# A change to a kernel

A Trainium2 kernel in Tile. Each change is traced through the code before it is run; then its result is given, and at the end why.

## The inputs

From the reference program:

~~~python
kernel_name = 'mk_perceiver_d4_seqx_r4_d57b8e'
~~~

The reference program's inputs, by name, type and shape:

~~~text
x: float32 [1, 128, 256]
ctx_1024: float32 [1, 12544, 256]
fside_SxS2_0: float32 [128, 12544]
fside_BxS2_0: float32 [1, 12544]
mask_BxS2_ik0: int32 [1, 12544]
mask_Bx1x1xS2_fk0: float32 [1, 1, 1, 12544]
L0_xattn_q_w: float32 [256, 256]
L0_xattn_q_b: float32 [256]
L0_xattn_k_w: float32 [256, 256]
L0_xattn_k_b: float32 [256]
L0_xattn_v_w: float32 [256, 256]
L0_xattn_v_b: float32 [256]
L0_attn_Wq: float32 [256, 256]
L0_attn_bq: float32 [256]
L0_attn_Wk: float32 [256, 256]
L0_attn_bk: float32 [256]
L0_attn_Wv: float32 [256, 256]
L0_attn_bv: float32 [256]
L0_ffn_Wg: float32 [256, 16]
L0_ffn_bg: float32 [16]
L0_ffn_w1: float32 [16, 256, 256]
L0_ffn_b1: float32 [16, 1]
L0_ffn_w2: float32 [16, 256, 256]
L0_ffn_b2: float32 [16, 1]
L0_ffn_w3: float32 [16, 256, 256]
L0_ffn_b3: float32 [16, 1]
L1_xattn_Wk: float32 [256, 256]
L1_xattn_bk: float32 [256]
L1_xattn_Wv: float32 [256, 256]
L1_xattn_bv: float32 [256]
L1_xattn_Wq: float32 [256, 256]
L1_xattn_bq: float32 [256]
L1_xattn_Wo: float32 [256, 256]
L1_xattn_bo: float32 [256]
L1_attn_Wq: float32 [256, 256]
L1_attn_Wk: float32 [256, 256]
L1_attn_Wv: float32 [256, 256]
L1_attn_Wb: float32 [256, 4]
L1_attn_conv_q_w: float32 [256, 4]
L1_attn_conv_k_w: float32 [256, 4]
L1_attn_conv_v_w: float32 [256, 4]
L1_attn_ms_w3: float32 [256, 3]
L1_attn_ms_w15: float32 [256, 15]
L1_attn_ms_w31: float32 [256, 31]
L1_attn_kernel_mix_w: float32 [192, 64]
L1_attn_channel_mixer_w: float32 [256, 256]
L1_attn_fusion_w1: float32 [268, 512]
L1_attn_fusion_b1: float32 [512]
L1_attn_fusion_w2: float32 [512, 12]
L1_attn_fusion_b2: float32 [12]
L1_attn_o_norm_w: float32 [64]
L1_attn_Wo: float32 [256, 256]
L1_ffn_gate_w: float32 [256, 8]
L1_ffn_w1: float32 [8, 256, 512]
L1_ffn_b1: float32 [8, 512]
L1_ffn_ln1_g: float32 [8, 512]
L1_ffn_ln1_b: float32 [8, 512]
L1_ffn_w2: float32 [8, 512, 256]
L1_ffn_b2: float32 [8, 256]
L1_ffn_ln_g: float32 [256]
L1_ffn_ln_b: float32 [256]
L2_xattn_wq: float32 [256, 256]
L2_xattn_bq: float32 [256]
L2_xattn_wk: float32 [256, 256]
L2_xattn_bk: float32 [256]
L2_xattn_wv: float32 [256, 256]
L2_xattn_bv: float32 [256]
L2_xattn_wo: float32 [256, 256]
L2_xattn_bo: float32 [256]
L2_attn_W: float32 [256, 768]
L2_ffn_w1: float32 [256, 1024]
L2_ffn_b1: float32 [1024]
L2_ffn_w2: float32 [1024, 256]
L2_ffn_b2: float32 [256]
L3_xattn_Wq: float32 [256, 256]
L3_xattn_bq: float32 [256]
L3_xattn_Wk: float32 [256, 256]
L3_xattn_bk: float32 [256]
L3_xattn_Wv: float32 [256, 256]
L3_xattn_bv: float32 [256]
L3_xattn_Wo: float32 [256, 256]
L3_xattn_bo: float32 [256]
L3_attn_ln_w: float32 [256]
L3_attn_ln_b: float32 [256]
L3_attn_w_qkv: float32 [768, 256]
L3_attn_w_out: float32 [256, 256]
L3_ffn_centroids: float32 [8, 256]
L3_ffn_ln_g: float32 [8, 256]
L3_ffn_ln_b: float32 [8, 256]
L3_ffn_w1: float32 [8, 1024, 256]
L3_ffn_b1: float32 [8, 1024]
L3_ffn_w2: float32 [8, 256, 1024]
L3_ffn_b2: float32 [8, 256]
~~~

## The kernel

This version passes the check below. Parts that the changes do not touch are left out, as marked.

~~~python
import math
from contextlib import ExitStack
import numpy as np
import concourse.bass as bass
import concourse.tile as tile
from concourse import mybir
from concourse._compat import with_exitstack
F32 = mybir.dt.float32
I32 = mybir.dt.int32
AF = mybir.ActivationFunctionType
ALU = mybir.AluOpType
AX = mybir.AxisListType
PSUM = bass.MemoryType.PSUM
DRAM = bass.MemoryType.DRAM
P = 128
D = 256
S2 = 12544
NKT = S2 // P
SB = 1024
ST = 512
NSB = -(-S2 // SB)
NST = -(-S2 // ST)
CROSS = ("l0x", "l1x", "l2x", "l3x")
# ... lines 24 to 33 left out
    ("l2x_qb", 4), ("l2x_kb", 2), ("l2f_b1", 8),
    ("l3x_qb", 4), ("l3x_kb", 2), ("l3a_w", 2), ("l3a_b", 2),
    ("l3f_c", 16), ("l3f_g", 16), ("l3f_b", 16), ("l3f_b1", 64), ("l3f_b2", 256),
]
ROWS = [
    ("l0x_vb", 256), ("l0a_vb", 256), ("l0f_b1", 16), ("l0f_b2", 16), ("l0f_b3", 16),
    ("l1x_vb", 256), ("l1x_ob", 256), ("l1a_fb2", 12), ("l1a_on", 64),
    ("l1f_lg", 256), ("l1f_lb", 256), ("l2x_vb", 256), ("l2x_ob", 256), ("l2f_b2", 256),
    ("l3x_vb", 256), ("l3x_ob", 256),
]
CONSTS = [("ident", 128), ("add_ge", 128), ("one_ge", 128), ("one_lt", 128), ("window", 128),
          ("cos", 64), ("sin", 64)]
def _offsets(table):
    out, at = {}, 0
    for name, n in table:
        out[name] = (at, n)
        at += n
    return out, at
COL_AT, NCOL = _offsets(COLS)
ROW_AT, NROW = _offsets(ROWS)
CONST_AT, NCONST = _offsets(CONSTS)
def _gelu_kinks():
    at = [0.25 * i for i in range(17)]
    even = [0.5 * a * math.erf(a / math.sqrt(2.0)) for a in at]
    slope = [(even[i + 1] - even[i]) / 0.25 for i in range(16)]
    return [(at[i], slope[i] - (slope[i - 1] if i else 0.0)) for i in range(16)]
class Net:
    def __init__(self, ctx, tc, io):
        self.tc, self.nc, self.io = tc, tc.nc, io
        nc = self.nc
        cp = ctx.enter_context(tc.tile_pool(name="const", bufs=1))
        self.small = ctx.enter_context(tc.tile_pool(name="small", bufs=2))
        self.xp = ctx.enter_context(tc.tile_pool(name="x", bufs=2))
# ... lines 67 to 73 stand in the diff
        self.cst = cp.tile([P, NCONST], F32, name="cst", tag="cst")
        nc.sync.dma_start(out=self.cst, in_=io["cst"])
        self.cols = cp.tile([P, NCOL], F32, name="cols", tag="cols")
        nc.scalar.dma_start(out=self.cols, in_=io["cols"])
        self.rows = cp.tile([P, NROW], F32, name="rows", tag="rows")
        nc.gpsimd.dma_start(out=self.rows, in_=io["rows"].to_broadcast([P, NROW]))
        self.eps = {}
        for e in (EPS, 1e-6):
            t = cp.tile([P, 1], F32, name=f"eps{len(self.eps)}", tag=f"eps{len(self.eps)}")
            nc.vector.memset(t, e)
            self.eps[e] = t
# ... lines 85 to 90 stand in the diff
    def col(self, name):
        at, n = COL_AT[name]
        return self.cols[:, at : at + n]
    def row(self, name):
        at, n = ROW_AT[name]
        return self.rows[:, at : at + n]
    def one(self, name):
        if self.every:
            self.count += 1
            if self.count % self.every == 0:
# ... lines 101 to 120 stand in the diff
                vx = self.dp.tile([4, P, n // P, 68], F32, name=f"{name}_vx{b}",
                                  tag=f"{name}_vx{b}")
                self.kx[name, b], self.vx[name, b] = kx, vx
# ... lines 124 to 130 stand in the diff
        name, b, n, row, kx = self.blocks[at]
        nc, s = self.nc, b * SB
        if b == 0:
            w = self.bp.tile([P, 1024], F32, name=f"{name}_kvw", tag="kvw", bufs=2)
            nc.sync.dma_start(out=w, in_=self.io[f"w_{name}_kv"])
            self.kvw[name] = w
        c = self.bp.tile([P, 2, SB], F32, name=f"{name}_c{b}", tag="ctx", bufs=2)
        nc.sync.dma_start(out=c[:, :, :n],
                          in_=self.io["ctxT"][:, s : s + n].rearrange("(c p) k -> p c k", p=P))
        self.ctx[name, b] = c
        for i, src in enumerate((self.io["ones"], row)):
            nc.gpsimd.dma_start(out=kx[:, i, :], in_=src[:, s : s + n].to_broadcast([16, n]))
    def project(self, at, name, b, n, kx, vx):
        nc = self.nc
        s = b * SB
        t = {}
        def keys(half, a, m, last):
# ... lines 148 to 154 stand in the diff
            ps = self.bank(f"{name}_k{half}_{s + a}")
            self.mm(ps[:, :m], [wk[:, c, half * P : (half + 1) * P] for c in range(2)],
                    [self.ctx[name, b][:, c, a : a + m] for c in range(2)])
            nc.scalar.activation(t["k"][:, a : a + m], ps[:, :m], AF.Identity,
                                 bias=self.col(f"{name}_kb")[:, half : half + 1])
            if last:
                for h in range(8):
# ... lines 162 to 167 stand in the diff
                ones = t["v"].rearrange("p g a (j e) -> p (g a j) e", e=17)
                nc.gpsimd.memset(ones[:, :, 16:17], 1.0)
            ps = self.bank(f"{name}_v{s // P + a}")
            for i in range(2):
                self.mm(ps.rearrange("p (g i f) -> p g i f", g=4, i=2)[:, :, i, :],
                        [self.ctx[name, b][:, c, (a + i) * P : (a + i + 1) * P] for c in range(2)],
                        [wv[:, c, :].rearrange("p (g f) -> p g f", g=4) for c in range(2)])
            out = t["v"][:, :, a % 4 : a % 4 + 2, :].rearrange("p g a (j e) -> p g (a j) e", e=17)
            src = ps.rearrange("p (g j e) -> p g j e", g=4, e=16)
            if self.side:
                nc.scalar.copy(out[:, :, :, 0:16], src)
            else:
                nc.vector.tensor_copy(out[:, :, :, 0:16], src)
            if last or a % 4 == 2:
                lo = a // 4 * 4
                nc.gpsimd.dma_start(
                    out=vx[:, :, lo : a + 2, :].rearrange("g p a e -> p g (a e)"),
                    in_=t["v"][:, :, : a + 2 - lo, :].rearrange("p g a e -> p g (a e)"))
        out = []
# ... lines 187 to 195 stand in the diff
        while self.loaded < min(len(self.plan), at + 2):
            name, i = self.plan[self.loaded]
            src = self.io[name] if i is None else self.io[name][i]
            t = self.wp.tile([P, WT], F32, name=f"w{self.loaded}", tag="w")
            self.nc.gpsimd.dma_start(out=t[:, : src.shape[1]], in_=src)
            self.tiles[self.plan[self.loaded]] = t
            self.loaded += 1
        return self.tiles.pop(key)
    def rstd(self, var, eps, n, name):
        nc = self.nc
        s = self.small.tile([P, n], F32, name=f"{name}_s", tag=f"sd{n}")
        nc.scalar.activation(s, var, AF.Sqrt, bias=self.eps[eps])
        r = self.small.tile([P, n], F32, name=f"{name}_r", tag=f"rs{n}")
        nc.vector.reciprocal(r, s)
        return r
    def norm(self, out, x, name):
        nc = self.nc
        st = self.small.tile([P, nc.vector.BN_STATS_DIM], F32, name=f"{name}_st", tag="bnst")
        nc.vector.bn_stats(out=st, in_=x)
        mv = self.small.tile([P, nc.vector.BN_AGGR_DIM], F32, name=f"{name}_mv", tag="bnmv")
        nc.vector.bn_aggr(out=mv, in_=st)
        r = self.rstd(mv[:, 1:2], EPS, 1, name)
        nc.vector.tensor_scalar(out=out, in0=x, scalar1=mv[:, 0:1], scalar2=r,
                                op0=ALU.subtract, op1=ALU.mult)
    def transposed(self, pool, src, name, tag=None):
        nc = self.nc
        n = src.shape[1] // P
        out = pool.tile([P, n, P], F32, name=f"{name}T", tag=tag or f"{name}T")
        for at in range(0, n, 4):
            m = min(4, n - at)
            ps = self.one(f"{name}T_ps{at}")
            for j in range(m):
                nc.tensor.transpose(ps[:, j * P : (j + 1) * P],
                                    src[:, (at + j) * P : (at + j + 1) * P], self.ident)
# ... lines 230 to 233 left out
        xn = pool.tile([P, D], F32, name=f"{name}_xn", tag="xn")
        self.norm(xn, self.x, name)
        return xn, self.transposed(pool, xn, f"{name}_xn", tag="xnT")
    def mm(self, out, lhs, rhs):
        for i, (a, b) in enumerate(zip(lhs, rhs, strict=True)):
            self.nc.tensor.matmul(out, a, b, start=(i == 0), stop=(i == len(lhs) - 1))
    def softmax(self, pool, s, n, name, scale=1.0):
        nc = self.nc
        p, _, m = s.shape
        mx = self.small.tile([P, n], F32, name=f"{name}_mx", tag=f"smx{n}")[:p]
        nc.vector.tensor_reduce(out=mx, in_=s, axis=AX.X, op=ALU.max)
        nc.vector.tensor_tensor(out=s, in0=s, in1=mx.unsqueeze(2).to_broadcast([p, n, m]),
                                op=ALU.subtract)
        nc.scalar.activation(s, s, AF.Exp, scale=scale)
        sm = self.small.tile([P, n], F32, name=f"{name}_sm", tag=f"ssm{n}")[:p]
        nc.vector.tensor_reduce(out=sm, in_=s, axis=AX.X, op=ALU.add)
        rs = self.small.tile([P, n], F32, name=f"{name}_rs", tag=f"srs{n}")[:p]
        nc.vector.reciprocal(rs, sm)
        nc.vector.tensor_tensor(out=s, in0=s, in1=rs.unsqueeze(2).to_broadcast([p, n, m]),
                                op=ALU.mult)
    def first_max(self, pool, v, name):
        nc = self.nc
        mx = self.small.tile([P, 1], F32, name=f"{name}_m", tag="fm_m")
        nc.vector.tensor_reduce(out=mx, in_=v, axis=AX.X, op=ALU.max)
        order = self.small.tile([P, 8], F32, name=f"{name}_o", tag="fm_o")
        nc.vector.scalar_tensor_tensor(out=order, in0=v, scalar=mx, in1=self.rank8,
                                       op0=ALU.is_equal, op1=ALU.mult)
        nc.vector.tensor_reduce(out=mx, in_=order, axis=AX.X, op=ALU.max)
        hot = self.small.tile([P, 8], F32, name=f"{name}_h", tag=f"{name}_h")
        nc.vector.tensor_scalar(out=hot, in0=order, scalar1=mx, scalar2=None, op0=ALU.is_equal)
        return hot
    def add_to_x(self, parts, name):
        for i, part in enumerate(parts):
# ... lines 267 to 277 stand in the diff
            ep = es.enter_context(tc.tile_pool(name=f"{name}_e", bufs=2))
            w = self.weight((f"w_{name}", None))
            wq = w[:, 0:1024].rearrange("p (c f) -> p c f", c=2)
            wo = w[:, 1024:1536].rearrange("p (c f) -> p c f", c=2)
            xn, xnT = self.normed(pool, name)
            ps = self.bank(f"{name}_q")
            for g in range(4):
                self.mm(ps[:, g * P : (g + 1) * P], [wq[:, c, g * P : (g + 1) * P] for c in range(2)],
                        [xnT[:, c, :] for c in range(2)])
            qb = []
            for g in range(4):
                q = pool.tile([P, P], F32, name=f"{name}_qb{g}", tag=f"qb{g}")
                nc.vector.tensor_scalar(out=q, in0=ps[:, g * P : (g + 1) * P],
                                        scalar1=self.col(f"{name}_qb")[:, g : g + 1],
                                        scalar2=0.25, op0=ALU.add, op1=ALU.mult)
                qb.append(q)
            zero = pool.tile([1, P], F32, name=f"{name}_zero", tag="zero")
            nc.gpsimd.memset(zero, 0.0)
            lows = []
            for i in range(2):
                low = pool.tile([P, P], F32, name=f"{name}_low{i}", tag=f"low{i}")
                nc.gpsimd.memset(low, 0.0)
                lows.append(low)
            o = pool.tile([P, D], F32, name=f"{name}_o", tag="o")
            kt, vt, ft, gt, mxs, es_, acc = {}, {}, {}, {}, {}, {}, {}
            def fetch_k(k):
                g, i = divmod(k, NST)
                if g > 3:
                    return
# ... lines 307 to 313 stand in the diff
                        nc.sync.dma_start(out=t[32 * j : 32 * j + 18, :n],
                                          in_=self.kx[name, b][4 * g + j])
                    kt[g, b] = t
                if side:
                    f = ep.tile([P, ST], F32, name=f"{name}_f{k}", tag="f", bufs=3)
                    nc.sync.dma_start(out=f[:, :m], in_=self.io["fside"][:, s : s + m])
                    ft[k] = f
            def fetch_v(k):
                g, i = divmod(k, NST)
                if g > 3 or k < 0:
                    return
                s, m = i * ST, min(ST, S2 - i * ST)
# ... lines 326 to 331 stand in the diff
                if side:
                    f = ep.tile([P, ST // P, P], F32, name=f"{name}_g{k}", tag="ft", bufs=3)
                    nc.sync.dma_start(
# ... lines 335 to 361 stand in the diff
                    nc.vector.tensor_scalar(
                        out=lows[g % 2].rearrange("p (j r) -> p j r", r=32)[:, :, 0], in0=mx,
                        scalar1=-1.0, scalar2=None, op0=ALU.mult)
            def lower(g):
# ... lines 366 to 392 stand in the diff
                if i == 0:
                    acc[g] = self.psa.tile([P, 512], F32, name=f"{name}_acc{g}", tag="acc")
                    nc.tensor.matmul(acc[g][:, :P], zero, self.cst[0:1, :P], start=True,
                                     stop=False, skip_group_check=True)
                v, at, e = vt[g, s // SB], (s % SB) // P, es_.pop(k)
                for a in range(m // P):
                    for j in range(4):
                        nc.tensor.matmul(acc[g][32 * j : 32 * j + 17, :P],
                                         v[:, at + a, 17 * j : 17 * j + 17],
                                         e[:, j, a * P : (a + 1) * P], start=False,
                                         stop=(s // P + a == NKT - 1), skip_group_check=True)
                if i == NST - 1:
                    t = self.small.tile([P, P], F32, name=f"{name}_at{g}", tag="at")
                    nc.vector.tensor_copy(t, acc[g][:, :P])
                    acc[g] = t
            def finish(g):
                ps = self.bank(f"{name}_ot{g}")
                nc.tensor.transpose(ps[:, :P], acc[g], self.ident)
                oh = ps[:, :P].rearrange("p (h d) -> p h d", h=4)
                den = self.small.tile([P, 4], F32, name=f"{name}_dn{g}", tag="den")
                nc.vector.reciprocal(den, oh[:, :, 16])
                ov = o[:, g * 64 : (g + 1) * 64]
                nc.vector.tensor_tensor(out=ov.rearrange("p (h d) -> p h d", h=4),
# ... lines 416 to 443 stand in the diff
            nc.vector.tensor_tensor(out=o, in0=o, in1=self.row(f"{name}_vb"), op=ALU.add)
            self.every, self.side = 1, False
            if not project:
                self.add_to_x([o], name)
                return
            oT = self.transposed(pool, o, f"{name}_o", tag="oT")
            ps = self.one(f"{name}_pr")
            self.mm(ps[:, :D], [oT[:, c, :] for c in range(2)], [wo[:, c, :] for c in range(2)])
            self.add_to_x([ps[:, :D], self.row(f"{name}_ob")], name)
    def l0_attn(self):
        nc = self.nc
        with self.tc.tile_pool(name="l0a", bufs=1) as pool:
            w = self.weight(("w_l0a", None))
            wq, wk, wv = (w[:, i * 512 : (i + 1) * 512].rearrange("p (c f) -> p c f", c=2)
                          for i in range(3))
            xn, xnT = self.normed(pool, "l0a")
            xs = [xnT[:, c, :] for c in range(2)]
            qk = []
            for nm, wt, by in (("q", wq, 1.0 / 16.0), ("k", wk, 1.0)):
                ps = self.one(f"l0a_{nm}")
                t = pool.tile([P, 2, P], F32, name=f"l0a_{nm}T", tag=f"{nm}T")
                for f in range(2):
                    self.mm(ps[:, f * P : (f + 1) * P],
                            [wt[:, c, f * P : (f + 1) * P] for c in range(2)], xs)
                    nc.vector.tensor_scalar(out=t[:, f, :], in0=ps[:, f * P : (f + 1) * P],
                                            scalar1=self.col(f"l0a_{nm}b")[:, f : f + 1],
                                            scalar2=by, op0=ALU.add, op1=ALU.mult)
                qk.append(t)
            qT, kT = qk
            ps = self.one("l0a_v")
            self.mm(ps[:, :D], xs, [wv[:, c, :] for c in range(2)])
            v = pool.tile([P, D], F32, name="l0a_vs", tag="v")
            nc.vector.tensor_tensor(out=v, in0=ps[:, :D], in1=self.row("l0a_vb"), op=ALU.add)
# ... lines 477 to 485 left out
    def l0_ffn(self):
        nc = self.nc
        E = 16
        with self.tc.tile_pool(name="l0f", bufs=1) as pool, \
                self.tc.tile_pool(name="l0f_h", bufs=2) as hp:
# ... lines 491 to 510 left out
            gt = pool.tile([P, E, P], F32, name="l0f_gt", tag="gt")
            nc.vector.tensor_tensor(out=gt, in0=every, in1=own, op=ALU.is_gt)
# ... lines 513 to 516 left out
            nc.vector.tensor_tensor(out=gt, in0=gt, in1=every, op=ALU.add)
            rank = pool.tile([P, E], F32, name="l0f_rank", tag="rank")
            nc.vector.tensor_reduce(out=rank, in_=gt, axis=AX.X, op=ALU.add)
# ... lines 520 to 525 left out
            nc.vector.tensor_reduce(out=b3, in_=gb, axis=AX.X, op=ALU.add)
            acc = pool.tile([P, D], F32, name="l0f_acc", tag="acc")
            nc.vector.tensor_scalar(out=acc, in0=self.x, scalar1=b3, scalar2=None, op0=ALU.add)
            for e in range(E):
# ... lines 530 to 533 left out
                for i, bias in ((0, "l0f_b1"), (1, "l0f_b2")):
                    ps = self.one(f"l0f_h{e}_{i}")
# ... lines 536 to 538 left out
                    t = hp.tile([P, 2, P], F32, name=f"l0f_t{e}_{i}", tag=f"h{i}")
# ... lines 540 to 549 left out
    def l1_attn(self):
        nc = self.nc
        H, HD = 4, 64
        with self.tc.tile_pool(name="l1a", bufs=1) as pool, \
                self.tc.tile_pool(name="l1a_r", bufs=2) as rp:
# ... lines 555 to 600 left out
            nc.vector.tensor_reduce(out=ss, in_=sq, axis=AX.X, op=ALU.add)
# ... lines 602 to 612 left out
            for nm, src in (("q", qkn[:, 0:4, :]), ("k", qkn[:, 4:8, :]), ("b", kb)):
                ps = self.one(f"l1a_f{nm}")
                for h in range(H):
                    nc.tensor.transpose(ps[:HD, h * P : (h + 1) * P], src[:, h, :], self.ident)
# ... lines 617 to 635 left out
            for lvl in range(7):
                C, CT = sb(f"C{lvl}", "C", rp), sb(f"CT{lvl}", "CT", rp)
                for out, src, a in ((C, N, 0), (CT, NT, 1)):
                    nc.vector.tensor_tensor(
                        out=out, in0=src,
# ... lines 641 to 671 left out
            for i, n in enumerate((3, 15, 31)):
                mw = self.col(f"l1a_m{n}").rearrange("p (c j) -> p c j", c=2)
                for j in range(n):
                    at = 31 - n + j
                    for c in range(2):
                        out, src = cat[:, 2 * i + c, :], vp[:, c, at : at + P]
                        if j == 0:
                            nc.vector.tensor_scalar(out=out, in0=src, scalar1=mw[:, c, 0:1],
                                                    scalar2=None, op0=ALU.mult)
                        else:
                            nc.vector.scalar_tensor_tensor(out=out, in0=src,
                                                           scalar=mw[:, c, j : j + 1], in1=out,
                                                           op0=ALU.mult, op1=ALU.add)
            km = self.col("l1a_km").rearrange("p (i d) -> p i d", i=4)
            ps = self.one("l1a_y")
            for h, parts in enumerate((((0, 0), (1, 1)), ((1, 2), (2, 3)),
                                       ((3, 0), (4, 1)), ((4, 2), (5, 3)))):
                q = (h % 2) * HD
                self.mm(ps[q : q + HD, (h // 2) * P : (h // 2 + 1) * P],
                        [km[:, i, :] for _, i in parts], [cat[:, c, :] for c, _ in parts])
# ... lines 692 to 697 left out
            nc.vector.tensor_reduce(out=gx, in_=mix.rearrange("p m (h d) -> p (m h) d", d=HD),
                                    axis=AX.X, op=ALU.add, apply_absolute_value=True)
# ... lines 700 to 710 left out
            for f in range(4):
                fs = slice(f * P, (f + 1) * P)
# ... lines 713 to 724 left out
            for k in range(3):
                wk = wts[:, :, k : k + 1].to_broadcast([P, H, HD])
                part = mix[:, k, :].rearrange("p (h d) -> p h d", d=HD)
                if k == 0:
                    nc.vector.tensor_tensor(out=o, in0=part, in1=wk, op=ALU.mult)
                else:
                    t = rp.tile([P, H, HD], F32, name=f"l1a_ot{k}", tag="ot")
                    nc.vector.tensor_tensor(out=t, in0=part, in1=wk, op=ALU.mult)
# ... lines 733 to 736 left out
            nc.vector.tensor_reduce(out=ms, in_=osq, axis=AX.X, op=ALU.add)
# ... lines 738 to 748 left out
    def l1_ffn(self):
        nc = self.nc
        E = 8
        with self.tc.tile_pool(name="l1f", bufs=1) as pool, \
                self.tc.tile_pool(name="l1f_h", bufs=2) as hp:
# ... lines 754 to 771 left out
            nc.vector.tensor_reduce(out=sm, in_=comb, axis=AX.X, op=ALU.add)
# ... lines 773 to 778 left out
            for e in range(E):
# ... lines 780 to 789 left out
                for f in range(4):
                    fs = slice(f * P, (f + 1) * P)
                    nc.tensor.transpose(ps[:, fs], h[:, fs], self.ident)
                for f in range(4):
                    nc.scalar.activation(hT[:, f, :], ps[:, f * P : (f + 1) * P], AF.Gelu,
                                         scale=self.col("l1f_g")[:, e * 4 + f : e * 4 + f + 1],
# ... lines 796 to 815 left out
    def l2_attn(self):
        nc = self.nc
        with self.tc.tile_pool(name="l2a", bufs=1) as pool:
# ... lines 819 to 822 left out
            for i, nm in enumerate("qk"):
# ... lines 824 to 830 left out
                qk.append(t)
# ... lines 832 to 856 left out
    def l2_ffn(self):
        nc = self.nc
        with self.tc.tile_pool(name="l2f", bufs=1) as pool, \
                self.tc.tile_pool(name="l2f_r", bufs=2) as rp:
# ... lines 861 to 864 left out
            for i in range(2):
                ps = self.one(f"l2f_h{i}")
                for f in range(4):
                    ws = slice((4 * i + f) * P, (4 * i + f + 1) * P)
# ... lines 869 to 884 left out
            for i, (at, c) in enumerate(_gelu_kinks()):
# ... lines 886 to 906 left out
    def l3_attn(self):
        nc = self.nc
        H, HD = 4, 64
        with self.tc.tile_pool(name="l3a", bufs=1) as pool:
# ... lines 911 to 934 left out
            half = HD // 2
            for o, i in ((slice(0, half), slice(half, HD)), (slice(half, HD), slice(0, half))):
# ... lines 937 to 941 left out
            for i, nm in enumerate("qk"):
# ... lines 943 to 948 left out
                feat.append(t)
# ... lines 950 to 957 left out
            self.softmax(pool, s, H, "l3a", scale=1.0 / math.sqrt(HD))
# ... lines 959 to 969 left out
    def l3_ffn(self):
        nc = self.nc
        E = 8
        with self.tc.tile_pool(name="l3f", bufs=1) as pool, \
                self.tc.tile_pool(name="l3f_h", bufs=2) as hp:
# ... lines 975 to 990 left out
            for e in range(E):
# ... lines 992 to 994 left out
                for c in range(2):
                    at = slice(e * 2 + c, e * 2 + c + 1)
# ... lines 997 to 1001 left out
                ps = [self.one(f"l3f_h{e}_{i}") for i in range(2)]
# ... lines 1003 to 1010 left out
                ps = self.one(f"l3f_o{e}")
                self.mm(ps[:, :D], [h[:, f, :] for f in range(8)], [w2[:, f, :] for f in range(8)])
                nc.vector.scalar_tensor_tensor(out=acc, in0=ps[:, :D], scalar=gate[:, e : e + 1],
                                               in1=acc, op0=ALU.mult, op1=ALU.add)
            x = self.xp.tile([P, D], F32, name="l3f_xo", tag="x")
            nc.vector.tensor_copy(x, acc)
            self.x = x
    def masked_keys(self):
        nc = self.nc
        m = self.small.tile([NKT, P], I32, name="imask", tag="imask", bufs=1)
        nc.scalar.dma_start(out=m, in_=self.io["imask"])
        f = self.small.tile([NKT, P], F32, name="fmask", tag="fmask", bufs=1)
        nc.vector.tensor_scalar(out=f, in0=m, scalar1=0.0, scalar2=None, op0=ALU.is_gt)
        row = self.dp.tile([NKT, P], F32, name="mask_row", tag="mask_row")
        nc.scalar.dma_start(out=row, in_=f)
        return row.rearrange("(o a) p -> o (a p)", o=1)
    STEPS = {
        "l0x": ["w_l0x"], "l0a": ["w_l0a"], "l0f": [("w_l0f", e) for e in range(16)],
        "l1x": ["w_l1x"], "l1a": ["w_l1a0", "w_l1a1"], "l1f": [("w_l1f", e) for e in range(8)],
        "l2x": ["w_l2x"], "l2a": ["w_l2a"], "l2f": ["w_l2f1", "w_l2f2"],
        "l3x": ["w_l3x"], "l3a": ["w_l3a"],
        "l3f": [(n, e) for e in range(8) for n in ("w_l3f1", "w_l3f2")],
    }
    def run(self, steps):
        nc = self.nc
        for s in steps:
            self.plan += [w if isinstance(w, tuple) else (w, None) for w in self.STEPS[s]]
        self.rank8 = self.small.tile([P, 8], F32, name="rank8", tag="rank8", bufs=1)
        for i in range(8):
            nc.vector.memset(self.rank8[:, i : i + 1], float(8 - i))
        names = [n for n in CROSS if n in steps]
        rows = {"l1x": self.io["pad"], "l2x": self.io["ones"], "l3x": self.io["fmask"]}
        if "l0x" in names:
# ... lines 1044 to 1056 stand in the diff
            "l3a": self.l3_attn,
            "l3f": self.l3_ffn,
        }
        for s in steps:
            do[s]()
@with_exitstack
def kernel_body(ctx: ExitStack, tc: tile.TileContext, io, out, steps=tuple(Net.STEPS)):
    net = Net(ctx, tc, io)
    net.run(steps)
    tc.nc.sync.dma_start(out=out, in_=net.x)
def _chunks(w):
    n = w.shape[0] // P
    return w.reshape(n, P, -1).transpose(1, 0, 2).reshape(P, -1)
def _col(v, rows=P):
    return np.ascontiguousarray(v.reshape(-1, rows).T)
def _padded(v, lead=(0.0, 0.0)):
    v = v.reshape(16, 16, -1)
    out = np.zeros((16, 32, v.shape[2]), np.float32)
    out[:, 0], out[:, 1], out[:, 2:18] = lead[0], lead[1], v
    return out.reshape(512, -1)
def _constants():
    t = np.arange(P)
    row, col = t[:, None], t[None, :]
    inv = (1.0 / 10000.0 ** (np.arange(0, 64, 2, dtype=np.float32) / np.float32(64))).astype(np.float32)
    ang = (t[:, None].astype(np.float32) * inv[None, :]).astype(np.float32)
    sin = np.sin(ang)
    c = {
        "ident": row == col,
        "add_ge": np.where(col >= row, 0.0, NEG),
        "one_ge": col >= row,
        "one_lt": col < row,
        "window": np.where((row >= col) & (row - col < 32), 0.0, NEG),
        "cos": np.tile(np.cos(ang), 2),
        "sin": np.concatenate([-sin, sin], 1),
    }
    cst = np.concatenate([c[n].astype(np.float32) for n, _ in CONSTS], 1)
    lv = []
    for k in range(7):
        s = 1 << k
        lv.append((row // (2 * s) == col // (2 * s)) & ((row // s) % 2 == 1) & ((col // s) % 2 == 0))
    lv = np.stack([np.stack(lv), np.stack([m.T for m in lv])])
    return cst, np.ascontiguousarray(lv.transpose(2, 0, 1, 3).reshape(P, -1).astype(np.float32))
def _device_arrays(I):
# ... lines 1100 to 1102 left out
    ctx = I["ctx_1024"][0]
    a["ctxT"] = ctx.T
# ... lines 1105 to 1108 left out
    a["fmask"] = I["mask_Bx1x1xS2_fk0"].reshape(1, S2)
    a["cst"], a["levels"] = _constants()
    cat = lambda *ws: np.concatenate([_chunks(w) for w in ws], 1)
    a["ones"] = np.ones((1, S2), f32)
    def cross(name, q, k, v, o=None):
        a[f"w_{name}"] = cat(*(_padded(q.T).T,) if o is None else (_padded(q.T).T, o))
        a[f"w_{name}_kv"] = cat(k, v)
    cross("l0x", I["L0_xattn_q_w"].T, I["L0_xattn_k_w"].T, I["L0_xattn_v_w"].T)
    cross("l1x", *(I[f"L1_xattn_W{k}"] for k in "qkvo"))
    cross("l2x", *(I[f"L2_xattn_w{k}"] for k in "qkvo"))
    cross("l3x", *(I[f"L3_xattn_W{k}"] for k in "qkvo"))
# ... lines 1120 to 1133 left out
    km = I["L1_attn_kernel_mix_w"]
    z = np.zeros((64, 64), f32)
    km = np.concatenate([km[0:128], np.concatenate([km[128:192], z]),
                         np.concatenate([z, km[0:64]]), km[64:192]], 1)
    c = {
# ... lines 1139 to 1144 left out
        "l1a_wb": _chunks(I["L1_attn_Wb"]), "l1a_km": km, "l1a_fw1x": I["L1_attn_fusion_w1"][D:],
# ... lines 1146 to 1157 left out
    for name, (at, n) in COL_AT.items():
# ... lines 1159 to 1170 left out
    a["rows"] = np.concatenate([I[r[n]].reshape(1, -1) for n, _ in ROWS], 1)
# ... lines 1172 to 1186 left out
~~~

## The check

Each version is built for the chip and then run in the instruction-level simulator with its race detector on. The run must end, and the outputs must be finite and agree with the reference within bounds. A version can fail by a data race, a semaphore race, a deadlock, NaN or inf, wrong values, a read of memory that it has not written, or a refusal by the build. The simulator fills memory that was never written with NaN and refuses most reads of bytes that still belong to an earlier tile. Tile gives a tile its slot at its first write; tiles of one tag take their slots in the order in which the code first writes them, while other ready work may be reordered; a deadlock over slots is found when the kernel is built.

## Change 1, to the kernel above

~~~diff
--- before.py
+++ after.py
@@ -67,7 +67,7 @@
         self.wp = ctx.enter_context(tc.tile_pool(name="w", bufs=3))
         self.bp = ctx.enter_context(tc.tile_pool(name="bg", bufs=2))
         self.dp = ctx.enter_context(tc.tile_pool(name="scratch", bufs=1, space=DRAM))
-        self.ps1 = ctx.enter_context(tc.tile_pool(name="ps1", bufs=7, space=PSUM))
+        self.ps1 = ctx.enter_context(tc.tile_pool(name="ps1", bufs=1, space=PSUM))
         self.psa = ctx.enter_context(tc.tile_pool(name="psa", bufs=1, space=PSUM))
         self.x = self.xp.tile([P, D], F32, name="x0", tag="x")
         nc.sync.dma_start(out=self.x, in_=io["x"])
@@ -85,6 +85,7 @@
         self.ident = self.const("ident")
         self.plan, self.tiles, self.loaded = [], {}, 0
         self.jobs, self.every, self.count, self.side = [], 0, 0, False
+        self.turn, self.done = 0, set()
     def const(self, name):
         at, n = CONST_AT[name]
         return self.cst[:, at : at + n]
@@ -101,20 +102,21 @@
                 self.pump(1)
         return self.bank(name)
     def bank(self, name):
-        return self.ps1.tile([P, 512], F32, name=name, tag="one")
+        self.turn = (self.turn + 1) % 7
+        return self.ps1.tile([P, 512], F32, name=name, tag=f"bank{self.turn}")
     def pump(self, n):
         for _ in range(n):
             if self.jobs:
-                self.jobs.pop(0)[1]()
-    def until(self, name, block):
-        at = (CROSS.index(name), min(block, NSB - 1))
-        while self.jobs and self.jobs[0][0] <= at:
+                key, job = self.jobs.pop(0)
+                job()
+                self.done.add(key)
+    def until(self, *key):
+        while key not in self.done:
             self.pump(1)
     def projections(self, names, mask_rows):
         self.kx, self.vx, self.kvw, self.ctx, self.blocks = {}, {}, {}, {}, []
-        for l, name in enumerate(CROSS):
-            if name not in names:
-                continue
+        for name in names:
+            late = []
             for b in range(NSB):
                 n = min(SB, S2 - b * SB)
                 kx = self.dp.tile([16, 18, n], F32, name=f"{name}_kx{b}", tag=f"{name}_kx{b}")
@@ -124,7 +126,8 @@
                 at = len(self.blocks)
                 self.blocks.append((name, b, n, mask_rows[name], kx))
                 for part in self.project(at, name, b, n, kx, vx):
-                    self.jobs.append(((l, b), part))
+                    (late if b >= NSB - 2 and part[0][2][0] == "v" else self.jobs).append(part)
+            self.jobs += late
     def load(self, at):
         if at >= len(self.blocks):
             return
@@ -148,7 +151,8 @@
             if half == 0 and a == 0:
                 if at == 0:
                     self.load(0)
-                self.load(at + 1)
+                if b < NSB - 1:
+                    self.load(at + 1)
             wk = self.kvw[name][:, 0:512].rearrange("p (c f) -> p c f", c=2)
             if a == 0:
                 t["k"] = self.bp.tile([P, SB], F32, name=f"{name}_ks{b}_{half}", tag="kst")
@@ -162,6 +166,8 @@
                     nc.gpsimd.dma_start(out=kx[8 * half + h, 2:18, :],
                                         in_=t["k"][16 * h : 16 * h + 16, :n])
         def values(a, last):
+            if b == NSB - 1 and a == 0:
+                self.load(at + 1)
             wv = self.kvw[name][:, 512:1024].rearrange("p (c f) -> p c f", c=2)
             if a % 4 == 0:
                 t["v"] = self.bp.tile([P, 4, 4, 68], F32, name=f"{name}_vs{b}_{a}", tag="vst")
@@ -187,9 +193,13 @@
         for half in range(2):
             for a in range(0, n, 512):
                 m = min(512, n - a)
-                out.append(lambda half=half, a=a, m=m: keys(half, a, m, a + m == n))
+                last = a + m == n
+                key = (name, b, "k" if half and last else f"k{half}{a}")
+                out.append((key, lambda half=half, a=a, m=m, last=last: keys(half, a, m, last)))
         for a in range(0, n // P, 2):
-            out.append(lambda a=a: values(a, a + 2 == n // P))
+            last = a + 2 == n // P
+            key = (name, b, "v" if last else f"v{a}")
+            out.append((key, lambda a=a, last=last: values(a, last)))
         return out
     def weight(self, key):
         at = self.plan.index(key)
@@ -267,11 +277,12 @@
             x = self.xp.tile([P, D], F32, name=f"{name}_x{i}", tag="x")
             self.nc.vector.tensor_tensor(out=x, in0=self.x, in1=part, op=ALU.add)
             self.x = x
-    def cross(self, name, side=False, project=True, rate=(0.0,) * 5):
+    def cross(self, name, side=False, project=True, rate=(0.0,) * 5, burst={}):
         nc, tc = self.nc, self.tc
         self.every = 0
         self.side = side
         lead = NST + 2
+        batch = 1 if side else 2
         with ExitStack() as es:
             pool = es.enter_context(tc.tile_pool(name=f"{name}_p", bufs=1))
             kp = es.enter_context(tc.tile_pool(name=f"{name}_k", bufs=3))
@@ -307,7 +318,7 @@
                 s, m = i * ST, min(ST, S2 - i * ST)
                 if s % SB == 0:
                     b = s // SB
-                    self.until(name, b)
+                    self.until(name, b, "k")
                     n = min(SB, S2 - b * SB)
                     t = kp.tile([P, SB], F32, name=f"{name}_kt{g}_{b}", tag="kt", bufs=17)
                     for j in range(4):
@@ -326,6 +337,7 @@
                 if s % SB == 0:
                     b = s // SB
                     n = min(SB, S2 - b * SB)
+                    self.until(name, b, "v")
                     v = kp.tile([P, SB // P, 68], F32, name=f"{name}_vt{g}_{b}", tag="vt")
                     nc.sync.dma_start(out=v[:, : n // P, :], in_=self.vx[name, b][g])
                     vt[g, b] = v
@@ -335,27 +347,33 @@
                         out=f[:, : m // P, :],
                         in_=self.io["fsideT"][s : s + m, :].rearrange("(a p) q -> p a q", p=P))
                     gt[k] = f
-            def maxima(k):
+            def score_s(k, heads):
                 g, i = divmod(k, NST)
                 s, m = i * ST, min(ST, S2 - i * ST)
-                if i == 0:
+                if g not in mxs:
                     mxs[g] = pool.tile([P, 4, NST], F32, name=f"{name}_mxs{g}", tag="mxs", bufs=2)
                 t, at = kt[g, s // SB], s % SB
-                banks = [self.bank(f"{name}_s{k}_{j}") for j in range(4)]
-                for j in range(4):
-                    r = slice(32 * j, 32 * j + 18)
-                    nc.tensor.matmul(banks[j][:, :m], qb[g][r, :], t[r, at : at + m],
-                                     start=True, stop=True)
-                for j in range(4):
-                    if side:
-                        junk = ep.tile([P, ST], F32, name=f"{name}_j{k}_{j}", tag="junk", bufs=1)
-                        nc.vector.tensor_tensor_reduce(
-                            out=junk[:, :m], in0=banks[j][:, :m], in1=ft[k][:, :m], scale=1.0,
-                            scalar=-3.0e38, op0=ALU.add, op1=ALU.max,
-                            accum_out=mxs[g][:, j, i : i + 1])
-                    else:
-                        nc.vector.tensor_reduce(out=mxs[g][:, j, i : i + 1], in_=banks[j][:, :m],
-                                                axis=AX.X, op=ALU.max)
+                banks = {j: self.bank(f"{name}_s{k}_{j}") for j in heads}
+                def products():
+                    for j in heads:
+                        r = slice(32 * j, 32 * j + 18)
+                        nc.tensor.matmul(banks[j][:, :m], qb[g][r, :], t[r, at : at + m],
+                                         start=True, stop=True)
+                def drain():
+                    for j in heads:
+                        if side:
+                            junk = ep.tile([P, ST], F32, name=f"{name}_j{k}_{j}", tag="junk",
+                                           bufs=1)
+                            nc.vector.tensor_tensor_reduce(
+                                out=junk[:, :m], in0=banks[j][:, :m], in1=ft[k][:, :m], scale=1.0,
+                                scalar=-3.0e38, op0=ALU.add, op1=ALU.max,
+                                accum_out=mxs[g][:, j, i : i + 1])
+                        else:
+                            nc.vector.tensor_reduce(out=mxs[g][:, j, i : i + 1],
+                                                    in_=banks[j][:, :m], axis=AX.X, op=ALU.max)
+                return products, drain
+            def raised(k):
+                g, i = divmod(k, NST)
                 if i == NST - 1:
                     mx = self.small.tile([P, 4], F32, name=f"{name}_mx{g}", tag="mx")
                     nc.vector.tensor_reduce(out=mx, in_=mxs[g], axis=AX.X, op=ALU.max)
@@ -366,27 +384,51 @@
                 ps = self.bank(f"{name}_mr{g}")
                 nc.tensor.matmul(ps[:, :P], lows[g % 2], self.ident, start=True, stop=True)
                 nc.vector.tensor_tensor(out=qb[g], in0=qb[g], in1=ps[:, :P], op=ALU.add)
-            def exps(k):
+            def score_t(k, heads):
                 g, i = divmod(k, NST)
                 s, m = i * ST, min(ST, S2 - i * ST)
                 t, at = kt[g, s // SB], s % SB
-                banks = [self.bank(f"{name}_t{k}_{j}") for j in range(4)]
-                for a in range(m // P):
-                    for j in range(4):
-                        r = slice(32 * j, 32 * j + 18)
-                        nc.tensor.matmul(banks[j][:, a * P : (a + 1) * P],
-                                         t[r, at + a * P : at + (a + 1) * P], qb[g][r, :],
-                                         start=True, stop=True)
-                e = ep.tile([P, 4, ST], F32, name=f"{name}_e{k}", tag="e", bufs=2)
-                for j in range(4):
-                    src = banks[j][:, :m]
-                    if side:
-                        nc.vector.tensor_tensor(
-                            out=e[:, j, :m], in0=src,
-                            in1=gt[k][:, : m // P, :].rearrange("p a q -> p (a q)"), op=ALU.add)
-                        src = e[:, j, :m]
-                    nc.scalar.activation(e[:, j, :m], src, AF.Exp)
-                es_[k] = e
+                banks = {j: self.bank(f"{name}_t{k}_{j}") for j in heads}
+                if k not in es_:
+                    es_[k] = ep.tile([P, 4, ST], F32, name=f"{name}_e{k}", tag="e",
+                                     bufs=batch + 1)
+                e = es_[k]
+                def products():
+                    for a in range(m // P):
+                        for j in heads:
+                            r = slice(32 * j, 32 * j + 18)
+                            nc.tensor.matmul(banks[j][:, a * P : (a + 1) * P],
+                                             t[r, at + a * P : at + (a + 1) * P], qb[g][r, :],
+                                             start=True, stop=True)
+                def drain():
+                    for j in heads:
+                        src = banks[j][:, :m]
+                        if side:
+                            nc.vector.tensor_tensor(
+                                out=e[:, j, :m], in0=src,
+                                in1=gt[k][:, : m // P, :].rearrange("p a q -> p (a q)"),
+                                op=ALU.add)
+                            src = e[:, j, :m]
+                        nc.scalar.activation(e[:, j, :m], src, AF.Exp)
+                return products, drain
+            def scores(ke, km):
+                if ke is None and km is None:
+                    return
+                if ke is None:
+                    sets = [[(score_s, km, (0, 1, 2, 3))]]
+                elif km is None:
+                    sets = [[(score_t, ke, (0, 1, 2, 3))]]
+                else:
+                    sets = [[(score_t, ke, (0, 1)), (score_s, km, (2, 3))],
+                            [(score_s, km, (0, 1)), (score_t, ke, (2, 3))]]
+                for part in sets:
+                    parts = [make(k, heads) for make, k, heads in part]
+                    for products, _ in parts:
+                        products()
+                    for _, drain in parts:
+                        drain()
+                if km is not None:
+                    raised(km)
             def values(k):
                 g, i = divmod(k, NST)
                 s, m = i * ST, min(ST, S2 - i * ST)
@@ -416,28 +458,33 @@
                                         in0=oh[:, :, 0:16],
                                         in1=den.unsqueeze(2).to_broadcast([P, 4, 16]),
                                         op=ALU.mult)
-            layer, due = CROSS.index(name), 0.0
-            n_own = 4 * 2 * NSB - 4
+            due, total, waiting = 0.0, 4 * NST, []
+            n_own = sum(1 for b in range(NSB) for _ in range(min(SB, S2 - b * SB) // 128))
             with tc.manual_schedule():
                 for k in (0, 1):
                     fetch_k(k)
-                for at in range(4 * NST + lead + 2):
+                for at in range(total + lead + 2):
                     fetch_k(at + 2)
                     fetch_v(at + 2 - lead)
-                    if 0 <= at - lead < 4 * NST:
-                        exps(at - lead)
-                    if at < 4 * NST:
-                        maxima(at)
-                    if at < 4 * NST + 1 and at % NST == 0 and at > 0:
+                    ke = at - lead if 0 <= at - lead < total else None
+                    km = at if at < total else None
+                    scores(ke, km)
+                    if 0 < at <= total and at % NST == 0:
                         lower(at // NST - 1)
-                    left = sum(1 for (l, _), _ in self.jobs if l == layer)
-                    self.pump(min(left, max(0, min(n_own, 4 * (at + 6)) - (n_own - left))))
+                    left = sum(1 for (n, _, _), _ in self.jobs if n == name)
+                    goal = min(n_own - 5, 4 * (at + 6)) if at < lead else n_own
+                    self.pump(min(left, max(0, goal - (n_own - left))))
+                    self.pump(burst.get(at - lead, 0))
                     due += rate[min(4, max(0, at - 2) // NST)]
-                    if due >= 2.0:
-                        self.pump(2)
-                        due -= 2.0
-                    if 0 <= at - lead - 1 < 4 * NST:
-                        values(at - lead - 1)
+                    while due >= 1.0:
+                        self.pump(1)
+                        due -= 1.0
+                    if waiting and (len(waiting) >= batch or waiting[-1] % NST == NST - 1):
+                        for k in waiting:
+                            values(k)
+                        waiting = []
+                    if ke is not None:
+                        waiting.append(ke)
                     g, i = divmod(at - lead - 1 - NST, NST)
                     if i == 0 and 0 <= g < 4:
                         finish(g)
@@ -1044,13 +1091,14 @@
             rows["l0x"] = self.masked_keys()
         self.projections(names, rows)
         do = {
-            "l0x": lambda: self.cross("l0x", project=False, rate=(0.0, 0.15, 0.15, 0.15, 0.15)),
+            "l0x": lambda: self.cross("l0x", project=False, rate=(0.0, 0.12, 0.12, 0.12, 0.12),
+                                      burst={0: 2, 1: 2}),
             "l0a": self.l0_attn,
             "l0f": self.l0_ffn,
-            "l1x": lambda: self.cross("l1x", side=True, rate=(0.25, 1.0, 1.0, 1.0, 0.5)),
+            "l1x": lambda: self.cross("l1x", side=True, rate=(0.25, 1.0, 1.0, 1.0, 0.2)),
             "l1a": self.l1_attn,
             "l1f": self.l1_ffn,
-            "l2x": lambda: self.cross("l2x", rate=(0.75, 0.0, 0.0, 0.0, 0.0)),
+            "l2x": lambda: self.cross("l2x", burst={0: 3, 1: 3, 25: 2, 50: 2, 75: 2}),
             "l2a": self.l2_attn,
             "l2f": self.l2_ffn,
             "l3x": lambda: self.cross("l3x"),
~~~

### Trace

1. The hunks in order.
 - `ps1` drops from `bufs=7` to `bufs=1`.
 - `self.turn` and `self.done` are new.
 - `bank` rotates over tags `bank0`..`bank6`.
 - `pump` records keys, and `until` waits on an exact key.
 - `projections` moves the value jobs of blocks 11 and 12 to a `late` list.
 - `load(at + 1)` moves from keys to values for block 12 (tags `ctx`, `kvw`).
 - Jobs become `(key, lambda)`.
 - `cross` gains `burst` and `batch`.
 - `fetch_v` gains an `until`.
 - `maxima` and `exps` become `score_s`, `score_t`, `raised` and `scores`; tag `e` has `batch + 1` slots.
 - The main loop gets new pump goals and a `waiting` list.
 - `run` has new rates and bursts.

2. PSUM space. Seven tags with one slot of `[P, 512]` F32 (2 KiB, one bank) make 7 banks, and `acc` in `psa` makes 8. PSUM has 8, so it fits.

3. Job counts. `NSB` is 13, with a last block of 256 keys, and `NST` is 25. A full block has 4 key and 4 value jobs. Block 12 has 2 key jobs and 1 value job. The total is 12*8 + 3 = 99, while the new `n_own` is 12*8 + 2 = 98. Does the mismatch hurt? At the start `n_own - left` is -1, so one job more than the goal is pumped. From `at >= lead` the request is 98 - (98 - left) = left, so the rest is drained exactly. The earlier constant was 100, off by one the other way. With goal `n_own - 5` = 93, `left` stops at 5, which is exactly the late list (4 + 1). `min(left, ...)` keeps this pump within the layer.

4. Can `until` spin for ever? It asks for `(name, b, "k")` or `(name, b, "v")`. Keys give `"k"` at `half and last`: half 1, a=512 for a full block and a=0 for block 12. Values give `"v"` at a=6, or at a=0 for block 12. Both exist for b = 0..12, and `fetch_k`/`fetch_v` return for g > 3. `part[0][2][0] == "v"` reads the first letter of the third key field. The loop ends.

5. Contents behind a key. `"k"` is the last key job of a block, after both halves. The rows `kx[:, 0:2, :]` come from `load(b)`. For blocks 1..12 that runs in the keys of b-1. For the next layer's block 0 it runs in values of block 12, which precede that layer's keys in `self.jobs`. For the late blocks, `fetch_v` reaches b=11 at at + 2 - 27 = 22, so at=47; the late jobs were pumped at at=27, and the new `until` covers the rest. No unwritten read of `kx` or `vx` follows.

6. Tag `ctx`, 2 slots, across the reordering. Keys of 11 load c12, taking c10's slot; values of 10 were queued before. Keys of 12 load nothing. Values of 11 read c11 four times. Values of 12 at a=0 load c13 into c11's slot, whose readers all stand earlier. Had the load stayed in keys of 12, c13 would have waited on later code; `if b < NSB - 1:` closes that. Keys of 13 then load c14 into c12's slot after values of 12. `kvw` holds the current and next layer only. `kst` and `vst` live inside one half or one group of four.

7. Bank rotation in `scores`. A mixed trip takes four banks, say 1, 2 (`score_t` heads 0, 1) and 3, 4 (`score_s` heads 2, 3), multiplies, then drains. The second set takes 5, 6, 0 and 1; bank 1 was head 0 of `score_t`, and its `AF.Exp` is issued in the first drain. Its release therefore depends only on earlier code. Within a set the four row groups write four separate banks, which the Trainium skill's PSUM page demands of different row tiles. Two engines reusing one bank pass through the slot release, so a collision is not left open.

8. Is any bank held across seven later `bank` calls? With one slot per tag that could deadlock, unlike the shared pool of seven. In `project`, `lower`, `finish`, the `_q` product and the visible layer code each bank is written and read at once. `l3f_h` holds two across at most a few turns: `one` pumps before it allocates, and each job takes one bank. A hold over four further `one` calls would be needed when jobs are pending. Parts of the layer bodies are left out, so that remains unchecked; no printed line shows such a hold.

9. Tag `e`, batch 2, 3 slots. ke=0: `waiting` = [0]. ke=1: [0, 1]. ke=2: e2 is written with e0 and e1 live, then values 0 and 1 run, leaving [2]. ke=4: e2, e3 and e4 are live. At the group end ke=24 flushes 22, 23; ke=25 flushes [24] through `waiting[-1] % NST == NST - 1`. Three suffice. With side, batch 1 and 2 slots: e0 and e1, then values 0.

10. Tag `vt`, 3 slots, now that values run up to two trips late. ke=2 fetches k=4: b0, b1 and b2 live. ke=4 fetches b3 after values 0, 1 released b0 at ke=2. At the border: ke=22 has b10, b11, b12, then flushes 20, 21; ke=23 fetches group 1's b0 into b10's slot; ke=24 flushes 22, 23; ke=25 fetches group 1's b1 into b11's slot, with b12 still held. ke=27 holds b0, b1 and b2 of group 1. Never four. `ft`, `f` and `kt` keep their read distances, since fetches still precede the scoring.

11. Maxima and lowering. `mxs[g]` columns for heads 2, 3 then 0, 1 are all written before `raised(km)`. `lower(0)` runs at at=25, after `raised(24)` and before `score_t` of k=0 at at=27; the last, `lower(3)`, runs at at=100, before k=75 at at=102. Each score uses the right form of `qb[g]`.

12. The accumulator and end. With batch 2, values 24 copies `acc[0]` at ke=25; `finish(0)` comes at at-lead=26; values 25 first writes the next `acc` at at-lead=27. At the end, with batch 2, ke=99 flushes 97 and 98, at-lead=100 flushes 99, and `finish(3)` falls on at-lead=101, the last trip of `range(total + lead + 2)`. No value is lost, and sums are added in the same k order.

13. SBUF. One more `e` slot adds 4*512*4 = 8 KiB to layers without side. The side layer keeps two slots and also holds `f` (6 KiB), `ft` (6 KiB) and `junk` (2 KiB), 14 KiB that the others lack. In those `cross` pools the new use stays at least 6 KiB under that of `l1x`, which is unchanged.

14. Weighing. No fault was met. The riskiest new access is the write of a reused `bank` tag while an older tile is alive; in the attention loop the drains issued before the next set close it. The group-end flush closes the `acc` and `vt` risk. What remains is a long-held bank in the omitted layer bodies, which could be a deadlock at build. The forecast is a pass.

Verdict before the run: it passes the check (chance of passing: 84 in 100).

### Result

The version passed the check. It also gave the right result on a Trainium2 chip.

## Why change 1 passed

A near version deadlocked:

~~~text
DeadlockException: Deadlock detected!
Tile w4_7177 (needed by I-7178, InstDMACopy from kernel.py::207) is waiting for a slot of tag 'w' of pool 'w' (bufs=3); all of that tag's slots are held by w1_220, w2_6936, w3_7128.
Tile l1x_c0_1324 (needed by I-1325, InstDMACopy from kernel.py::141) is waiting for a slot of tag 'ctx' of pool 'bg' (bufs=2); all of that tag's slots are held by l0x_c11_1175, l0x_c12_1272.
If the tiles on a line above must be live at the same time, raise bufs= for their tag or give some of them another tag.
  line 1228, in kernel: with tile.TileContext(nc) as tc:
~~~

From that version to this one:

~~~diff
--- before.py
+++ after.py
@@ -152,5 +152,6 @@
                 if at == 0:
                     self.load(0)
-                self.load(at + 1)
+                if b < NSB - 1:
+                    self.load(at + 1)
             wk = self.kvw[name][:, 0:512].rearrange("p (c f) -> p c f", c=2)
             if a == 0:
@@ -166,4 +167,6 @@
                                         in_=t["k"][16 * h : 16 * h + 16, :n])
         def values(a, last):
+            if b == NSB - 1 and a == 0:
+                self.load(at + 1)
             wv = self.kvw[name][:, 512:1024].rearrange("p (c f) -> p c f", c=2)
             if a % 4 == 0:
~~~

The easiest place to break was tag `ctx` (2 slots) once `self.jobs += late` put the value jobs of blocks 11 and 12 behind the keys of block 12. Those values still read `self.ctx[name, b]`. If the keys of block 12 load the next layer's block 0, that load needs the slot of c11, whose last readers are the values of block 11, placed later in the code. The load would wait on code behind it: inside `tc.manual_schedule()`, which fixes the order on each engine, the waiting load holds up the later `kt` fetches on `nc.sync`, and the matmuls of those values stand behind score matmuls that need these fetches, so that code cannot run ahead of it.

`if b < NSB - 1:` suppresses that load in the keys. `if b == NSB - 1 and a == 0:` issues it in the values of block 12, after all four value jobs of block 11.

The near version calls `self.load(at + 1)` in the keys of every block. Its message shows the case: `l1x_c0_1324` waits for `ctx` while `l0x_c11_1175` and `l0x_c12_1272` hold both slots. The two hunks change nothing but where that load stands. The line about `w4_7177` is likely a consequence: weight slots stay held because the stalled l0x work cannot finish. The deciding rule, slots held for readers later in the code under the fixed engine order of `tc.manual_schedule()`, comes from the kernel, the stated Tile behaviour and the message.

The trace in hindsight. The forecast was right. Step 6 decided it: it followed c10 to c14 through the two slots, named the load in the keys of block 12 as the one that would wait on later code, and quoted the guard. The recounts hold: 99 jobs against `n_own` 98, 5 late jobs, three live `e` tiles, three live `vt` tiles at the group border, and the last flush at at-lead=100. Step 8 rested partly on left-out layer bodies; the pass settles its doubt that a bank might be held across seven later `bank` calls and deadlock the build. The pass also agrees with the space argument of step 13.

To carry over. When a change defers some readers of a rotating tag, list each later first write of that tag and check that the readers of the tile whose slot it takes stand before it in the code, also where a prefetch crosses into the next layer.
